# A change to a kernel

A Trainium2 kernel in raw Bass. Each change is traced through the code before it is run; then its result is given, and at the end why.

## The inputs

From the reference program:

~~~python
kernel_name = 'mk_conv_seq_d2_conv_nchw128_03a95c'
~~~

The reference program's inputs, by name, type and shape:

~~~text
x: float32 [32, 128, 64, 64]
L0_conv_od_weight: float32 [4, 128, 1, 3, 3]
L0_conv_fc_w: float32 [16, 128]
L0_conv_bn_gamma: float32 [16]
L0_conv_bn_beta: float32 [16]
L0_conv_bn_mean: float32 [16]
L0_conv_bn_var: float32 [16]
L0_conv_ch_w: float32 [128, 16]
L0_conv_ch_b: float32 [128]
L0_conv_sp_w: float32 [9, 16]
L0_conv_sp_b: float32 [9]
L0_conv_ke_w: float32 [4, 16]
L0_conv_ke_b: float32 [4]
L0_conv_b1_w: float32 [128, 128]
L0_conv_b1_b: float32 [128]
L0_conv_b2_w: float32 [128, 128]
L0_conv_b2_b: float32 [128]
L0_conv_ln_w: float32 [128]
L0_conv_ln_b: float32 [128]
L1_conv_W_in: float32 [128, 512]
L1_conv_conv_w: float32 [256, 2]
L1_conv_conv_b: float32 [256]
L1_conv_W_x: float32 [256, 40]
L1_conv_W_dt: float32 [8, 256]
L1_conv_b_dt: float32 [256]
L1_conv_A_log: float32 [256, 16]
L1_conv_D: float32 [256]
L1_conv_W_out: float32 [256, 128]
L1_conv_gn_gamma: float32 [128]
L1_conv_gn_beta: float32 [128]
~~~

## The kernel

This version passes the check below. Parts that the changes do not touch are left out, as marked.

~~~python
from contextlib import ExitStack
import concourse.bass as bass
import concourse.mybir as mybir
import numpy as np
F32 = mybir.dt.float32
BF16 = mybir.dt.bfloat16
ALU = mybir.AluOpType
ACT = mybir.ActivationFunctionType
AX = mybir.AxisListType
LN_EXP = "natural_log_exp_and_others"
P = 128
H = W = 64
L = H * W
T = 512
CH = L // T
ROWS = T // W
DI = 2
NS = 16
DSUB = P // NS
SUB = 2 * P // DSUB
SLOTS = SUB // 2
QUADS = SUB // 4
R = 8
NDBL = R + 2 * NS
KK = 4
AA = 16
TAPS = 9
HQ = 4
RD = 4
RX = 3
BN_EPS, LN_EPS, GN_EPS = 1e-5, 1e-6, 1e-5
GROUPS = 4
NJ = 4
NQ = NS // NJ
DG = 4
DW = P // DG
QUADS = DI * NQ
NT = QUADS * DG
RA = 3
HQ = 4
NB = 2
PE_XH, PE_Z, PE_DBL, PE_DT, PE_OUT = (1, 2), (3, 5), 7, 10, 18
PE_CONV = (8, 9, 11, 12, 13, 14, 15, 16, 17)
PE_Y, PE_GC, PE_VAR = 19, 24, 27
ACT_XZ, ACT_DBL, ACT_SP, ACT_DT, ACT_OUT = 5, 9, (12, 13, 14), 17, 23
ACT_CONV, ACT_GELU, ACT_SQ, ACT_RSTD = 18, 21, 26, 29
DVE_NORM, DVE_Y1, DVE_DT, DVE_Y0, DVE_GATE = 0, 8, 16, 24, 23
GN_STATS, GN_SUM, GN_MOM, GN_RSTD, GN_SCALE, GN_SILU = 24, 25, 25, 27, 28, 29
GN_ADD = {29: (0, 1, 2), 30: (3, 4, 5), 31: (6, 7)}
def subgroup(i):
    u = i // 2
    return u // 8, 2 * (u % 2) + i % 2, (u % 8) // 2
HURRIED = (15, 31)
BANK = [0, 1, 2]
for tile in range(3, NT):
    BANK.append(BANK[tile - (2 if tile in HURRIED else 4 if tile - 1 in HURRIED else 3)])
AGE = [2 if tile in HURRIED else 4 if (tile - 1) % NT in HURRIED else 3 for tile in range(NT)]
assert all(BANK[tile] == BANK[tile - AGE[tile]] for tile in range(NT))
BY_DVE = (0, 2, 3, 4, 6)
ND, SHARED, SPLIT = len(BY_DVE), 3, 2
PE_SHARED, DVE_SHARED = 6, 8
POOL_CHUNKS, POOL_SLOTS, ATT_CHUNK = (1, 2, 3, 4), (10, 11), CH - 3
ATT_FC, ATT_H, ATT_MM, ATT_SUM, ATT_EXP, ATT_WTS = 24, 25, 26, 28, 29, 31
def slot(q):
    return 1 + q // 2 % 2 if q % 2 else 0
def build_program(nc, a, out):
    B = a["x"].shape[0]
    x_d = a["x"].rearrange("b c h w -> b c (h w)")
    o_d = out.rearrange("b c h w -> b c (h w)")
    dt_d = nc.dram_tensor("dt_d", [2, DI, P, T], F32, kind="Internal").ap()
    dtx_d = nc.dram_tensor("dtx_d", [2, DI, P, T], F32, kind="Internal").ap()
    bc_d = nc.dram_tensor("bc_d", [2, 2 * NS, T], F32, kind="Internal").ap()
    ctx = ExitStack()
    with ctx:
        def sb(name, shape, dt=F32):
            return ctx.enter_context(nc.sbuf_tensor(name, shape, dt))
        def sem(name):
            return ctx.enter_context(nc.semaphore(name))
        names = ["fc_wT", "bn", "ch_wT", "ch_b", "spke_wT", "spke_b", "od", "b1T", "b2T", "vec0", "W_in", "cw_rows",
                 "cb", "Wx", "wdt", "Dv", "Wout", "gn", "ident", "center", "ones", "gblock"]
        early = ["W_in", "cw_rows"]
        w = {n: sb("w_" + n, list(a[n].shape)) for n in names if n not in early}
        Wz = sb("Wz", [P, 2 * P])
        W_taps = sb("W_taps", [P, 2, 2 * P])
        A_neg = sb("A_neg", [P, DI, NQ, DG])
        D_diag = sb("D_diag", [P, DI, P])
        dsum = sb("dsum", [P, DW])
        bsel = sb("bsel", [NDBL + 1, NQ, P])
        part = sb("part", [P, CH])
        bn_s = sb("bn_s", [AA, 4])
        nch_b = sb("nch_b", [P, 1])
        h_att = sb("h_att", [AA, CH + 1])
        hrep = sb("hrep", [AA, P])
        att = sb("att", [P, 40])
        wts = sb("wts", [P, TAPS])
        diag = sb("diag", [P, TAPS, P])
        eps = sb("eps", [P, 3])
        x1 = sb("x1", [P, 1 + L])
        x1n = sb("x1n", [P, 1 + 2 * T])
# ... lines 100 to 102 left out
        gmv = sb("gmv", [P, 6])
        xin = sb("xin", [P, 2, (ROWS + 2) * W])
        gbuf = sb("gbuf", [P, T])
        sq = sb("sq", [P, T])
        ysb = sq
# ... lines 108 to 123 left out
        ps_a = ctx.enter_context(nc.psum_tensor("ps_a", [P, RA, T], F32))
        ps_b = ctx.enter_context(nc.psum_tensor("ps_b", [P, T], F32))
        ps_acc = ctx.enter_context(nc.psum_tensor("ps_acc", [P, T], F32))
        pp = ctx.enter_context(nc.psum_tensor("pp", [P, 3, T], F32))
        def x1_cols(c, shift=0):
            c = c % CH
            return (x1n if c < 2 else x1)[:, 1 - shift + c * T:1 - shift + (c + 1) * T]
        s13, den9 = att[:, 0:13], att[:, 22:31]
        ke, ksum, kmx, ech, chs = att[:, 31:35], att[:, 35:36], att[:, 36:37], att[:, 37:38], att[:, 38:39]
        (w_loaded, image_in, pool_in, pool_done, setup_act, att_pe, att_act, att_dve, att_done, consts_ready,
         batch_done, diag_ready, x_loaded_even, conv_done, y_evac, y12_done, gelu_done, g_done, gc_done, sq_done,
         var_done, rstd_done, x1_done, xh_mm, xh_done, dbl_mm, dbl_done, dt_mm, sp_done, step_done, dt_done, dtx_done,
         z_mm, z_done, exp_done, bsel_mm, bmul_dve, bmul_pool, scan_done, cmul_done, carry_done,
         sum_done, yz_done, out_mm, o_done, gst_done, gmm_done, gmv_done, grs_done, gsc_done, silu_done,
         fin_done, stored, lnv_done, t_done, t2_done, dt_out, dtx_out, bc_out) = [sem(n) for n in (
             "w_loaded image_in pool_in pool_done setup_act att_pe att_act att_dve att_done consts_ready "
             "batch_done diag_ready x_loaded_even conv_done y_evac y12_done gelu_done g_done gc_done sq_done "
             "var_done rstd_done x1_done xh_mm xh_done dbl_mm dbl_done dt_mm sp_done step_done dt_done dtx_done "
             "z_mm z_done exp_done bsel_mm bmul_dve bmul_pool scan_done cmul_done carry_done "
             "sum_done yz_done out_mm o_done gst_done gmm_done gmv_done grs_done gsc_done silu_done "
             "fin_done stored lnv_done t_done t2_done dt_out dtx_out bc_out").split()]
        x_loaded = [x_loaded_even, sem("x_loaded_odd")]
        wait_taken, kept, att_step, a_loaded = sem("wait_taken"), sem("kept"), sem("att_step"), sem("a_loaded")
        first_done = sem("first_done")
        dt_repd = [sem("dt_repd_0"), sem("dt_repd_1")]
        dtx_repd = [sem("dtx_repd_0"), sem("dtx_repd_1")]
        bc_repd = [sem("bc_repd_even"), sem("bc_repd_odd")]
        n_weights = len(names) + 1
        block = ctx.enter_context(nc.Block())
        mm = nc.tensor.matmul
        @block.sync
        def _(sp_e):
            for k in range(CH):
                sp_e.dma_start(o[:, k * T:(k + 1) * T], x_d[0, :, k * T:(k + 1) * T]).then_inc(image_in, 16)
            for n in names:
                sp_e.dma_start(w[n][:], a[n]).then_inc(w_loaded, 16)
            sp_e.dma_start(Wz[:], a["W_in"][:, 2 * P:4 * P]).then_inc(w_loaded, 16)
            def load_pool(b, c):
                sp_e.wait_ge(x1_done, b * CH + c + 2)
                sp_e.sem_inc(wait_taken, 1)
                for k, dst in enumerate((gbuf, sq)):
                    col = (2 * POOL_CHUNKS.index(c) + k) * T
                    sp_e.dma_start(dst[:], x_d[bass.ds(b + 1, 1), :, col:col + T].rearrange("o c l -> (o c) l")
                                   ).then_inc(pool_in, 16)
            def load_x(b, c):
                if not (isinstance(b, int) and b * CH + c < 2):
                    sp_e.wait_ge(x1_done, b * CH + c - 1)
                    sp_e.sem_inc(wait_taken, 1)
                r0, r1 = max(ROWS * (c % CH) - 1, 0), min(ROWS * (c % CH + 1) + 1, H)
                d0 = r0 - (ROWS * (c % CH) - 1)
                sp_e.dma_start(xin[:, c % 2, d0 * W:(d0 + r1 - r0) * W],
                               x_d[bass.ds(b + c // CH, 1), :, r0 * W:r1 * W].rearrange("o c l -> (o c) l")
                               ).then_inc(x_loaded[c % 2], 16)
# ... lines 177 to 221 left out
            def store(b):
                for k in range(4):
                    sp_e.wait_ge(fin_done, b * CH + 2 * (k + 1))
                    sp_e.sem_inc(wait_taken, 1)
                    sp_e.dma_start(o_d[bass.ds(b, 1), :, k * (L // 4):(k + 1) * (L // 4)].rearrange("o c l -> (o c) l"),
                                   o[:, k * (L // 4):(k + 1) * (L // 4)]).then_inc(stored, 16)
            def chunk(b, c, end):
                if c + 2 < end:
                    load_x(b, c + 2)
                if c in POOL_CHUNKS and end > CH:
                    load_pool(b, c)
                if c + 1 < end:
                    spread_bc(b, c + 1)
                    spread_dtx(b, c + 1, 0)
                    spread_dt(b, c + 1, 0)
                    spread_dtx(b, c + 1, 1)
                    spread_dt(b, c + 1, 1)
                if c == CH:
                    store(b)
# ... lines 241 to 255 left out
        def _(pe):
            pe.wait_ge(w_loaded, 16 * n_weights)
            def att_hidden(b):
                pe.wait_ge(pool_done, CH * (b + 1))
                mm(pp[0:AA, 1, 0:CH], w["fc_wT"][:], part[:], start=True, stop=True).then_inc(att_pe, 1)
            def att_heads(b):
                pe.wait_ge(att_act, 3 * b + 2)
                mm(pp[:, 1, 16:18], w["ch_wT"][:], hrep[:, 0:2], start=True, stop=True, skip_group_check=True)
                mm(pp[:, 1, 32:45], hrep[:], w["spke_wT"][:], start=True, stop=True,
                   skip_group_check=True).then_inc(att_pe, 1)
            def conv(b, c, t0, t1):
                taps = [4, 0, 1, 2, 3, 5, 6, 7, 8]
                rows = xin[:, c % 2, :].rearrange("p (r w) -> p r w", w=W)
                acc = pp[:, 2, :].rearrange("p (r w) -> p r w", w=W)
                for n in range(t0, t1):
                    kh, kw = divmod(taps[n], 3)
                    ra, rb = (1 if c % CH == 0 and kh == 0 else 0), (ROWS - 1 if c % CH == CH - 1 and kh == 2 else ROWS)
                    ca, cb = (1 if kw == 0 else 0), (W - 1 if kw == 2 else W)
                    last = mm(acc[:, ra:rb, ca:cb], diag[:, taps[n], :], rows[:, ra + kh:rb + kh, ca + kw - 1:cb + kw - 1],
                              start=(n == 0), stop=(n == TAPS - 1))
                if t1 == TAPS:
                    last.then_inc(conv_done, 1)
            def step_conv(b, c, t0, t1):
                if t0 == 0:
                    pe.wait_ge(x_loaded[c % 2], 16 * (b * (CH // 2) + c // 2 + 1))
                    if c % CH == 0:
                        pe.wait_ge(diag_ready, b + c // CH + 1)
                    if not (isinstance(b, int) and b * CH + c < 2):
                        pe.wait_ge(z_done, 2 * (b * CH + c - 1))
                conv(b, c, t0, t1)
            def step_y(b, c):
                pe.wait_ge(y_evac, b * CH + c + 1)
                if not (isinstance(b, int) and b * CH + c == 0):
                    pe.wait_ge(dt_done, b * CH + c)
                mm(pp[:, 2, :], w["b1T"][:], ysb[:], start=True, stop=True)
                mm(pp[:, 0, :], w["b2T"][:], ysb[:], start=True, stop=True).then_inc(y12_done, 1)
            def step_gc(b, c):
                pe.wait_ge(g_done, b * CH + c + 1)
                mm(pp[:, 2, :], w["center"][:], gbuf[:], start=True, stop=True).then_inc(gc_done, 1)
            def step_var(b, c):
                pe.wait_ge(sq_done, b * CH + c + 1)
                mm(pp[:, 0, :], w["ones"][:], sq[:], start=True, stop=True).then_inc(var_done, 1)
            def step_xh(b, c, d):
                if d == 0:
                    pe.wait_ge(x1_done, b * CH + c + 1)
                    if c == 2:
                        pe.wait_ge(kept, b + 1)
                elif not (isinstance(b, int) and b * CH + c < 3):
                    pe.wait_ge(o_done, b * CH + c - 2)
                mm(pp[:, d, :], W_taps[:, 1, d * P:(d + 1) * P], x1_cols(c), start=True, stop=False)
                mm(pp[:, d, :], W_taps[:, 0, d * P:(d + 1) * P], x1_cols(c, shift=1), start=False,
                   stop=True).then_inc(xh_mm, 1)
            def step_dbl(b, c):
                pe.wait_ge(xh_done, 2 * (b * CH + c + 1))
                if not (isinstance(b, int) and b * CH + c == 0):
                    pe.wait_ge(z_done, 2 * (b * CH + c))
                for d in range(DI):
                    last = mm(pp[0:NDBL, 0, :], w["Wx"][:, d, :], xh[:, c % 2, d, :], start=(d == 0), stop=(d == 1))
                last.then_inc(dbl_mm, 1)
            def step_dt(b, c):
                pe.wait_ge(dbl_done, b * CH + c + 1)
                for d in range(DI):
                    last = mm(pp[:, d, :], w["wdt"][:, d * P:(d + 1) * P], dbl[0:NDBL + 1, c % 2, :], start=True, stop=True)
                last.then_inc(dt_mm, 1)
            def step_z(b, c, d, alone=False):
                if d == 0:
                    pe.wait_ge(x1_done, b * CH + c + 1 + (0 if alone else 1))
                elif not alone:
                    pe.wait_ge(xh_done, 2 * (b * CH + c + 1) + 1)
                mm(pp[:, 2 - 2 * d, :], Wz[:, d * P:(d + 1) * P], x1_cols(c), start=True, stop=True).then_inc(z_mm, 1)
            def step_out(b, c, alone=False):
                pe.wait_ge(yz_done, 2 * (b * CH + c + 1))
                if not alone:
                    pe.wait_ge(dt_done, b * CH + c + 3)
                else:
                    pe.wait_ge(o_done, b * CH + c)
                for d in range(DI):
                    last = mm(pp[:, 1, :], w["Wout"][:, d, :], y[:, d, :], start=(d == 0), stop=(d == 1))
                last.then_inc(out_mm, 1)
            def group_sums(b):
                pe.wait_ge(gst_done, b + 1)
                mm(pp[:, 1, 0:2], w["gblock"][:], gst[:], start=True, stop=True).then_inc(gmm_done, 1)
            def select_b(b, c, q):
                n = (b * CH + c) * ND + BY_DVE.index(q)
                pe.wait_ge(dbl_done, b * CH + c + 1)
                if not (isinstance(n, int) and n == 0):
                    pe.wait_ge(bmul_dve, n)
                mm(ps_b[:], bsel[:, q % NQ, :], dbl[0:NDBL + 1, c % 2, :], start=True, stop=True).then_inc(bsel_mm, 1)
            def sum_states(b, c, q):
                n = (b * CH + c) * QUADS + q
                if q % NQ == 0:
# ... lines 347 to 349 left out
                    pe.wait_ge(xh_done, 2 * (b * CH + c + 1))
                    mm(ps_acc[:], D_diag[:, d, :], xh[:, c % 2, d, :], start=True, stop=False, skip_group_check=True)
                pe.wait_ge(cmul_done, n + 1)
                for g in range(DG):
                    last = mm(ps_acc[DW * g:DW * g + DW, :], dsum[:], hq[:, q % HQ, g, :], start=False,
                              stop=(q % NQ == NQ - 1), skip_group_check=True)
                last.then_inc(sum_done, 1)
            def chunk(b, c, end):
                for u in range(NT):
                    s, g = divmod(u, DG)
                    if g == 0 and s % 2 == 0:
                        if s + 2 < QUADS:
                            select_b(b, c, s + 2)
                        elif c + 1 < end:
                            select_b(b, c + 1, 0)
                    if u == PE_SHARED:
                        select_b(b, c, SHARED)
                    if c + 1 < end:
                        for d in range(DI):
                            if u == PE_XH[d]:
                                step_xh(b, c + 1, d)
                    for d in range(DI):
                        if u == PE_Z[d]:
                            step_z(b, c, d, alone=c + 1 >= end)
                    if g == 2:
                        if s >= 2:
                            sum_states(b, c, s - 2)
                        elif c:
                            sum_states(b, c - 1, s + QUADS - 2)
                    if c and u == PE_OUT:
                        step_out(b, c - 1, alone=c + 1 >= end)
                    if c + 1 < end:
                        if u == PE_DBL:
                            step_dbl(b, c + 1)
                        if u == PE_DT:
                            step_dt(b, c + 1)
                    if c + 2 < end:
                        for k in range(TAPS):
                            if u == PE_CONV[k]:
                                step_conv(b, c + 2, k, k + 1)
                        if u == PE_Y:
                            step_y(b, c + 2)
                        if u == PE_GC:
                            step_gc(b, c + 2)
                        if u == PE_VAR:
                            step_var(b, c + 2)
                    if c == CH and u == GN_SUM:
                        group_sums(b)
                    if c == ATT_CHUNK and end > CH:
                        if u == ATT_FC:
                            pe.wait_ge(o_done, b * CH + c)
                            att_hidden(b + 1)
                        if u == ATT_MM:
                            att_heads(b + 1)
            att_hidden(0)
            att_heads(0)
            step_conv(0, 0, 0, TAPS)
            step_y(0, 0)
            step_gc(0, 0)
            step_var(0, 0)
            step_xh(0, 0, 0)
            step_xh(0, 0, 1)
            step_dbl(0, 0)
            step_dt(0, 0)
            step_conv(0, 1, 0, TAPS)
            step_y(0, 1)
            step_gc(0, 1)
            step_var(0, 1)
            select_b(0, 0, 0)
            chunk(0, 0, CH + 3)
            with pe.Fori(0, B - 1, 1) as b:
                for c in range(1, CH + 1):
                    chunk(b, c, CH + 3)
# ... lines 423 to 430 left out
        def _(act):
            A = nc.scalar.activation
# ... lines 433 to 439 left out
            act.wait_ge(consts_ready, 4)
            A(bn_s[:, 0:1], w["bn"][:, 3:4], ACT.Ln, bias=eps[0:AA, 0:1]).then_inc(setup_act, 1)
            act.wait_ge(setup_act, 1)
            A(bn_s[:, 1:2], bn_s[:, 0:1], ACT.Exp, scale=-0.5).then_inc(setup_act, 1)
            def pool_part(src, k):
                A(src, src, ACT.Identity, scale=1.0 / L, accum_out=part[:, k:k + 1]).then_inc(pool_done, 1)
            def att_relu(b):
                act.wait_ge(att_pe, 2 * b + 1)
                A(h_att[:, 0:CH], pp[0:AA, 1, 0:CH], ACT.Identity, accum_out=h_att[:, CH:CH + 1]).then_inc(att_act, 1)
                act.wait_ge(att_act, 3 * b + 1)
                A(hrep[:], h_att[:, CH:CH + 1].to_broadcast([AA, P]), ACT.Relu, scale=bn_s[:, 2:3],
                  bias=bn_s[:, 3:4]).then_inc(att_act, 1)
            def att_exp(b):
                act.wait_ge(att_dve, 3 * b + 3)
                A(ke, s13[:, 9:13], ACT.Exp, bias=kmx, accum_out=ksum)
                A(pp[:, 1, 48:57], s13[:, 0:9], ACT.Exp, scale=-1.0)
                A(ech, pp[:, 1, 16:17], ACT.Exp, scale=-1.0, bias=nch_b[:]).then_inc(att_act, 1)
            def evac_conv(b, c):
                act.wait_ge(conv_done, b * CH + c + 1)
                A(ysb[:], pp[:, 2, :], ACT.Copy).then_inc(y_evac, 1)
            def gelu(b, c):
                act.wait_ge(y12_done, b * CH + c + 1)
                A(gbuf[:], pp[:, 2, :], ACT.Gelu, bias=w["vec0"][:, 0:1]).then_inc(gelu_done, 1)
            def square(b, c):
                act.wait_ge(gc_done, b * CH + c + 1)
                if not (isinstance(b, int) and b * CH + c < 3):
                    act.wait_ge(o_done, b * CH + c - 2)
                A(sq[:], pp[:, 2, :], ACT.Square).then_inc(sq_done, 1)
            def rstd(b, c):
                act.wait_ge(var_done, b * CH + c + 1)
                A(sq[:], pp[:, 0, :], ACT.Ln, bias=eps[:, 1:2]).then_inc(lnv_done, 1)
                act.wait_ge(lnv_done, b * CH + c + 1)
                A(sq[:], sq[:], ACT.Exp, scale=-0.5).then_inc(rstd_done, 1)
            def silu_xh(b, c, d):
                act.wait_ge(xh_mm, 2 * (b * CH + c) + d + 1)
                A(xh[:, c % 2, d, :], pp[:, d, :], ACT.Silu, bias=w["cb"][:, d:d + 1]).then_inc(xh_done, 1)
            def evac_dbl(b, c):
                act.wait_ge(dbl_mm, b * CH + c + 1)
                if not (isinstance(b, int) and b * CH + c < 2):
                    act.wait_ge(bc_out, 16 * (b * CH + c - 1))
                    act.wait_ge(bsel_mm, (b * CH + c - 1) * ND)
                A(dbl[0:NDBL, c % 2, :], pp[0:NDBL, 0, :], ACT.Copy).then_inc(dbl_done, 1)
            def softplus_tail(b, c, k):
                if k == 0:
                    act.wait_ge(dt_mm, b * CH + c + 1)
                    if not (isinstance(b, int) and b * CH + c == 0):
                        act.wait_ge(dtx_out, 16 * (b * CH + c))
                    A(sp[:], pp[:, 0:2, :], ACT.Abs).then_inc(sp_done, 1)
                else:
                    act.wait_ge(sp_done, 3 * (b * CH + c) + k)
                    if k == 1:
                        A(sp[:], sp[:], ACT.Exp, scale=-1.0).then_inc(sp_done, 1)
                    else:
                        A(sp[:], sp[:], ACT.Ln, bias=1.0).then_inc(sp_done, 1)
            def silu_z(b, c, d):
                act.wait_ge(z_mm, 2 * (b * CH + c) + d + 1)
                A(sz[:, c % 2, d, :], pp[:, 2 - 2 * d, :], ACT.Silu).then_inc(z_done, 1)
            def evac_out(b, c):
                act.wait_ge(out_mm, b * CH + c + 1)
                if c == 0:
                    act.wait_ge(stored, 64 * b + 16)
                A(o[:, c * T:(c + 1) * T], pp[:, 1, :], ACT.Identity, accum_out=osum[:, 0, c:c + 1])
                A(sq[:], pp[:, 1, :], ACT.Square, accum_out=osum[:, 1, c:c + 1]).then_inc(o_done, 1)
            def decay(b, c, i):
                n = (b * CH + c) * NT + i
                q, g = divmod(i, DG)
                if i % (DG * NQ) == 0:
                    act.wait_ge(dt_repd[q // NQ], 16 * NJ * (b * CH + c + 1))
                if not (isinstance(n, int) and n < RA):
                    act.wait_ge(scan_done, n - AGE[i] + 1)
                A(ps_a[:, BANK[i], :], dt_rep[:, q // NQ, g, :], ACT.Exp,
                  scale=A_neg[:, q // NQ, q % NQ, g:g + 1]).then_inc(exp_done, 1)
            def add_carry(b, c, i):
                q, g = divmod(i, DG)
                m = (b * CH + c) * QUADS + q
                if g == 0:
                    if q % 2:
                        act.wait_ge(bmul_pool, (b * CH + c) * (QUADS // 2) + q // 2 + 1)
                    if q in BY_DVE:
                        act.wait_ge(bmul_dve, (b * CH + c) * ND + BY_DVE.index(q) + 1)
                    act.wait_ge(carry_done, m - QUADS + 1)
                act.wait_ge(exp_done, (b * CH + c) * NT + i + 1)
                first = dbx[:, slot(q), g, 0:1]
                A(first, ps_a[:, BANK[i], 0:1], ACT.Identity, scale=carry[:, q, g:g + 1], bias=first).then_inc(first_done, 1)
            def keep_carry(b, c, q):
                n = (b * CH + c) * QUADS + q
                act.wait_ge(scan_done, DG * (n + 1))
                A(carry[:, q, :].unsqueeze(2), hq[:, q % HQ, :, T - 1:T], ACT.Copy).then_inc(carry_done, 1)
            def group_rstd(b):
                act.wait_ge(gmv_done, 3 * b + 3)
                A(gmv[:, 2:3], gmv[:, 2:3], ACT.Ln, bias=eps[:, 2:3]).then_inc(grs_done, 1)
                act.wait_ge(grs_done, 2 * b + 1)
                A(gmv[:, 3:4], gmv[:, 2:3], ACT.Exp, scale=-0.5).then_inc(grs_done, 1)
            def group_silu(b):
                act.wait_ge(gsc_done, 2 * b + 2)
                for k in range(CH):
                    if k >= 2:
                        act.wait_ge(fin_done, CH * b + k - 1)
                    A(pp[:, k % 2, :], o[:, k * T:(k + 1) * T], ACT.Silu, scale=gmv[:, 4:5],
                      bias=gmv[:, 5:6]).then_inc(silu_done, 1)
                act.preload_act_table_set(LN_EXP)
            def evac_dt(b, c):
                act.wait_ge(dtx_done, b * CH + c + 1)
                if not (isinstance(b, int) and b * CH + c == 0):
                    act.wait_ge(dt_out, 16 * (b * CH + c))
                A(dt[:], pp[:, 0:2, :], ACT.Copy).then_inc(dt_done, 1)
            def make_diag(b):
                act.wait_ge(att_done, b + 1)
                for k in range(TAPS):
                    last = A(diag[:, k, :], w["ident"][:], ACT.Identity, scale=wts[:, k:k + 1])
                last.then_inc(diag_ready, 1)
            def keep_first(b):
                act.wait_ge(x1_done, b * CH + 2)
                A(x1[:, 1:1 + 2 * T], x1n[:, 1:1 + 2 * T], ACT.Copy).then_inc(kept, 1)
            def chunk(b, c, end):
                for u in range(NT):
# ... lines 556 to 561 left out
                    if u + 2 < NT:
                        if c % CH and u != ACT_XZ + 1:
                            add_carry(b, c, u + 2)
                    elif c + 1 < end and (c + 1) % CH:
                        add_carry(b, c + 1, u + 2 - NT)
                    if c == CH and u == GN_SILU:
                        rstd(b, c + 2)
                        group_silu(b)
                    if u + RA < NT:
                        decay(b, c, u + RA)
                    elif c + 1 < end:
                        decay(b, c + 1, u + RA - NT)
                    if c and u == ACT_OUT:
                        evac_out(b, c - 1)
                    if c == 1 and u == 0:
                        keep_first(b)
                    if c in POOL_CHUNKS and end > CH and u in POOL_SLOTS:
                        k = POOL_SLOTS.index(u)
                        if k == 0:
                            act.wait_ge(pool_in, 32 * (b * len(POOL_CHUNKS) + c))
                        pool_part((gbuf, sq)[k][:], 2 * POOL_CHUNKS.index(c) + k)
                    if c == ATT_CHUNK and end > CH:
                        if u == ATT_H:
                            att_relu(b + 1)
                        if u == ATT_EXP:
                            att_exp(b + 1)
                    if c == CH - 2 and u == 0 and c + 2 < end:
                        act.wait_ge(conv_done, b * CH + CH)
                        make_diag(b + 1)
# ... lines 591 to 599 left out
                    if c + 1 < end:
# ... lines 601 to 604 left out
                        for k in range(3):
                            if u == ACT_SP[k]:
                                softplus_tail(b, c + 1, k)
                    if c + 2 < end:
                        if u == ACT_CONV:
                            evac_conv(b, c + 2)
                        if u == ACT_GELU:
                            gelu(b, c + 2)
                            act.preload_act_table_set(LN_EXP)
                        if u == ACT_SQ:
                            square(b, c + 2)
                        if u == ACT_RSTD and c != CH:
                            rstd(b, c + 2)
                    if c == CH and u == GN_RSTD:
                        group_rstd(b)
            act.wait_ge(image_in, 16 * CH)
            for k in range(CH):
                pool_part(o[:, k * T:(k + 1) * T], k)
            act.wait_ge(batch_done, 1)
            act.preload_act_table_set(LN_EXP)
            att_relu(0)
            att_exp(0)
            make_diag(0)
            evac_conv(0, 0)
            gelu(0, 0)
            act.preload_act_table_set(LN_EXP)
            square(0, 0)
            rstd(0, 0)
            silu_xh(0, 0, 0)
            silu_xh(0, 0, 1)
            act.preload_act_table_set(LN_EXP)
            evac_dbl(0, 0)
            for k in range(3):
                softplus_tail(0, 0, k)
            evac_dt(0, 0)
            evac_conv(0, 1)
            gelu(0, 1)
            act.preload_act_table_set(LN_EXP)
            square(0, 1)
            rstd(0, 1)
            act.wait_ge(a_loaded, 16 * DI * NJ * 4)
            A(A_neg[:], A_neg[:], ACT.Exp).then_inc(setup_act, 1)
            act.wait_ge(setup_act, 3)
            A(A_neg[:], A_neg[:], ACT.Copy, scale=-1.0).then_inc(setup_act, 1)
            act.wait_ge(setup_act, 4)
            for i in range(RA):
# ... lines 651 to 662 left out
        def _(dve):
# ... lines 664 to 668 left out
            dve.wait_ge(w_loaded, 16 * n_weights)
            v.tensor_reduce(dsum[:].unsqueeze(2), w["ident"][:].rearrange("p (k m) -> p m k", k=NJ), AX.X, ALU.add)
            for m in range(NQ):
                v.tensor_copy(bsel[:, m, :].rearrange("r (j w) -> r j w", j=NJ),
                              w["ident"][0:NDBL + 1, R + NJ * m:R + NJ * m + NJ].unsqueeze(2).to_broadcast([NDBL + 1, NJ, DW]))
            for d in range(DI):
                v.tensor_scalar(D_diag[:, d, :], w["ident"][:], w["Dv"][:, d:d + 1], None, ALU.mult)
            dve.wait_ge(setup_act, 2)
            v.tensor_tensor(bn_s[:, 2:3], bn_s[:, 1:2], w["bn"][:, 0:1], ALU.mult).then_inc(t_done, 1)
            dve.wait_ge(t_done, 1)
            v.tensor_tensor(bn_s[:, 3:4], bn_s[:, 2:3], w["bn"][:, 2:3], ALU.mult).then_inc(t_done, 1)
            dve.wait_ge(t_done, 2)
            v.tensor_tensor(bn_s[:, 3:4], w["bn"][:, 1:2], bn_s[:, 3:4], ALU.subtract)
            v.tensor_scalar(nch_b[:], w["ch_b"][:], -1.0, None, ALU.mult)
            for k in range(2):
                v.tensor_tensor(W_taps[:, k, :], w["W_in"][:, 0:2 * P], w["cw_rows"][:, k, :], ALU.mult)
            v.memset(x1[:, 0:1], 0.0).then_inc(batch_done, 1)
            dve.wait_ge(batch_done, 1)
            def att_sums(b):
                dve.wait_ge(att_pe, 2 * b + 2)
                v.tensor_tensor(s13, pp[:, 1, 32:45], w["spke_b"][:], ALU.add).then_inc(att_dve, 1)
                dve.wait_ge(att_dve, 3 * b + 1)
                v.tensor_reduce(kmx, s13[:, 9:13], AX.X, ALU.max).then_inc(att_dve, 1)
                dve.wait_ge(att_dve, 3 * b + 2)
                v.tensor_scalar(kmx, kmx, -1.0, None, ALU.mult).then_inc(att_dve, 1)
            def att_weights(b):
                acc = pp[:, 1, 64:64 + TAPS]
                dve.wait_ge(att_act, 3 * b + 3)
                v.tensor_scalar(chs, ech, 1.0, ksum, ALU.add, ALU.mult).then_inc(att_step, 1)
                dve.wait_ge(att_step, 7 * b + 1)
                v.tensor_scalar(den9, pp[:, 1, 48:57], 1.0, chs, ALU.add, ALU.mult).then_inc(att_step, 1)
                v.tensor_scalar(acc, w["od"][:, 0, :], ke[:, 0:1], None, ALU.mult).then_inc(att_step, 1)
                dve.wait_ge(att_step, 7 * b + 2)
                v.reciprocal(den9, den9).then_inc(att_step, 1)
                for k in range(1, KK):
                    dve.wait_ge(att_step, 7 * b + 3 + k)
                    v.scalar_tensor_tensor(acc, w["od"][:, k, :], ke[:, k:k + 1], acc, ALU.mult, ALU.add).then_inc(att_step, 1)
                dve.wait_ge(att_step, 7 * b + 7)
                v.tensor_tensor(wts[:], acc, den9, ALU.mult).then_inc(att_done, 1)
            def gate(b, c):
                dve.wait_ge(gelu_done, b * CH + c + 1)
                v.scalar_tensor_tensor(gbuf[:], pp[:, 0, :], w["vec0"][:, 1:2], gbuf[:], ALU.add, ALU.mult).then_inc(g_done, 1)
            def norm(b, c):
                dve.wait_ge(rstd_done, b * CH + c + 1)
                v.scalar_tensor_tensor(pp[:, 2, :], pp[:, 2, :], w["vec0"][:, 2:3], sq[:], ALU.mult, ALU.mult).then_inc(t2_done, 1)
            def add_input(b, c):
                dve.wait_ge(t2_done, b * CH + c + 1)
                v.scalar_tensor_tensor(x1_cols(c), pp[:, 2, :], w["vec0"][:, 3:4],
                                       xin[:, c % 2, W:W + T], ALU.add, ALU.add).then_inc(x1_done, 1)
            def softplus(b, c):
                dve.wait_ge(sp_done, 3 * (b * CH + c + 1))
                v.scalar_tensor_tensor(pp[:, 0:2, :], pp[:, 0:2, :], 0.0, sp[:], ALU.max, ALU.add).then_inc(step_done, 1)
            def dt_x(b, c):
                dve.wait_ge(step_done, b * CH + c + 1)
                v.tensor_tensor(dtx[:], pp[:, 0:2, :], xh[:, c % 2, :, :], ALU.mult).then_inc(dtx_done, 1)
            def y_gate(b, c, d):
                dve.wait_ge(sum_done, (b * CH + c) * QUADS + NQ * (d + 1))
                dve.wait_ge(z_done, 2 * (b * CH + c) + d + 1)
                if d == 0 and not (isinstance(b, int) and b * CH + c == 0):
                    dve.wait_ge(out_mm, b * CH + c)
                v.tensor_tensor(y[:, d, :], ps_acc[:], sz[:, c % 2, d, :], ALU.mult).then_inc(yz_done, 1)
            def weigh_inputs(b, c, q):
                d = q // NQ
                dve.wait_ge(bsel_mm, (b * CH + c) * ND + BY_DVE.index(q) + 1)
                if q % NQ == 0:
                    dve.wait_ge(dtx_repd[d], 16 * NJ * (b * CH + c + 1))
                n = (b * CH + c) * QUADS + q
                if not (isinstance(n, int) and n < 4):
                    dve.wait_ge(scan_done, DG * (n - (3 if q == SHARED else 1)))
                elif n == 2:
                    dve.wait_ge(scan_done, DG)
                m = SPLIT if q == SHARED else DG
                v.tensor_tensor(dbx[:, slot(q), 0:m, :], dtx_rep[:, d, 0:m, :],
                                ps_b[:].unsqueeze(1).to_broadcast([P, m, T]), ALU.mult).then_inc(bmul_dve, 1)
            def scan(b, c, i):
                q, g = divmod(i, DG)
# ... lines 745 to 756 left out
                v.tensor_tensor_scan(hq[:, q % HQ, g, :], ps_a[:, BANK[i], :], dbx[:, slot(q), g, :],
                                     0.0, ALU.mult, ALU.add).then_inc(scan_done, 1)
            def group_stats(b):
                dve.wait_ge(o_done, b * CH + CH)
                v.tensor_reduce(gst[:].unsqueeze(2), osum[:], AX.X, ALU.add).then_inc(gst_done, 1)
            def group_moments(b):
                dve.wait_ge(gmm_done, b + 1)
                v.tensor_scalar(gmv[:, 0:1], pp[:, 1, 0:1], -1.0, None, ALU.mult).then_inc(gmv_done, 1)
                dve.wait_ge(gmv_done, 3 * b + 1)
                v.scalar_tensor_tensor(gmv[:, 2:3], gmv[:, 0:1], gmv[:, 0:1], pp[:, 1, 1:2], ALU.mult,
                                       ALU.subtract).then_inc(gmv_done, 1)
                dve.wait_ge(gmv_done, 3 * b + 2)
                v.tensor_scalar(gmv[:, 2:3], gmv[:, 2:3], -1.0, 0.0, ALU.mult, ALU.max).then_inc(gmv_done, 1)
            def group_scale(b):
                dve.wait_ge(grs_done, 2 * b + 2)
                v.tensor_scalar(gmv[:, 4:5], gmv[:, 3:4], w["gn"][:, 0:1], None, ALU.mult).then_inc(gsc_done, 1)
                dve.wait_ge(gsc_done, 2 * b + 1)
                v.tensor_scalar(gmv[:, 5:6], gmv[:, 0:1], gmv[:, 4:5], w["gn"][:, 1:2], ALU.mult, ALU.add).then_inc(gsc_done, 1)
            def add_residual(b, k):
                s = slice(k * T, (k + 1) * T)
                dve.wait_ge(silu_done, CH * b + k + 1)
                v.tensor_tensor(o[:, s], pp[:, k % 2, :], x1[:, 1 + s.start:1 + s.stop], ALU.add).then_inc(fin_done, 1)
            def chunk(b, c, end):
                for u in range(NT):
                    s, g = divmod(u, DG)
                    scan(b, c, u)
                    if g == 1 and s % 2:
                        if s + 1 < QUADS:
                            weigh_inputs(b, c, s + 1)
                        elif c + 1 < end:
                            weigh_inputs(b, c + 1, 0)
                    if c and u == DVE_Y1:
                        y_gate(b, c - 1, 1)
                    if u == DVE_SHARED:
                        weigh_inputs(b, c, SHARED)
                    if u == DVE_Y0:
                        y_gate(b, c, 0)
                    if c + 1 < end:
                        if u == DVE_NORM:
                            norm(b, c + 1)
                            add_input(b, c + 1)
                        if u == DVE_DT:
                            softplus(b, c + 1)
                            dt_x(b, c + 1)
                    if c + 2 < end:
                        if u == DVE_GATE:
                            gate(b, c + 2)
                    if c == ATT_CHUNK and end > CH:
                        if u == ATT_SUM:
                            att_sums(b + 1)
                        if u == ATT_WTS:
                            att_weights(b + 1)
                    if c == CH:
                        if u == GN_STATS:
                            group_stats(b)
                        if u == GN_MOM:
                            group_moments(b)
                        if u == GN_SCALE:
                            group_scale(b)
                        for k in GN_ADD.get(u, ()):
                            add_residual(b, k)
            att_sums(0)
            att_weights(0)
            gate(0, 0)
            norm(0, 0)
            add_input(0, 0)
            softplus(0, 0)
            dt_x(0, 0)
            gate(0, 1)
            weigh_inputs(0, 0, 0)
            chunk(0, 0, CH + 3)
            with dve.Fori(0, B - 1, 1) as b:
                for c in range(1, CH + 1):
                    chunk(b, c, CH + 3)
            for c in range(1, CH):
                chunk(B - 1, c, CH)
            y_gate(B - 1, CH - 1, 1)
            group_stats(B - 1)
            group_moments(B - 1)
            group_scale(B - 1)
            for k in range(CH):
                add_residual(B - 1, k)
        @block.gpsimd
        def _(pool):
            g = nc.gpsimd
            def weigh_inputs(b, c, q):
                n = (b * CH + c) * QUADS + q
                d = q // NQ
                if q == 1:
                    pool.wait_ge(bc_repd[c % 2], 16 * 2 * NJ * (b * (CH // 2) + c // 2 + 1))
                if q % NQ == 1:
                    pool.wait_ge(dtx_repd[d], 16 * NJ * (b * CH + c + 1))
                if not (isinstance(n, int) and n < 4):
                    pool.wait_ge(scan_done, DG * (n - 3))
                m = SPLIT if q == SHARED else 0
                g.tensor_tensor(dbx[:, slot(q), m:, :], dtx_rep[:, d, m:, :],
                                b_rep[:, c % 2, q % NQ // 2, :].unsqueeze(1).to_broadcast([P, DG - m, T]),
                                ALU.mult).then_inc(bmul_pool, 1)
            def weigh_states(b, c, q):
                n = (b * CH + c) * QUADS + q
                quad = hq[:, q % HQ, :, :]
                pool.wait_ge(carry_done, n + 1)
                g.tensor_tensor(quad, quad, c_rep[:, c % 2, q % NQ, :].unsqueeze(1).to_broadcast([P, DG, T]),
                                ALU.mult).then_inc(cmul_done, 1)
            def chunk(b, c, end):
                for s in range(QUADS):
                    if s % 2 == 0:
                        weigh_inputs(b, c, s + 1)
                    if s:
                        weigh_states(b, c, s - 1)
                    elif c:
                        weigh_states(b, c - 1, QUADS - 1)
# ... lines 869 to 920 left out
def kernel(**inputs):
    import concourse.bacc as _bacc
    from concourse.bass_utils import run_bass_kernel_spmd as _run
    arrays = _layout(inputs)
    nc = _bacc.Bacc("TRN2", target_bir_lowering=False, num_devices=1)
    args = {n: nc.dram_tensor(f"in_{n}", v.shape, mybir.dt.from_np(v.dtype), kind="ExternalInput").ap()
            for n, v in arrays.items()}
    out = nc.dram_tensor("out", arrays["x"].shape, F32, kind="ExternalOutput").ap()
    build_program(nc, args, out)
    r = _run(nc, [{f"in_{n}": v for n, v in arrays.items()}], core_ids=[0])
    return r.results[0]["out"]
~~~

## The check

Each version is built for the chip and then run in the instruction-level simulator with its race detector on. The run must end, and the outputs must be finite and agree with the reference within bounds. A version can fail by a data race, a semaphore race, a deadlock, NaN or inf, wrong values, a read of memory that it has not written, or a refusal by the build. The simulator fills memory that was never written with NaN and refuses most reads of bytes that still belong to an earlier tile.

## Change 1, to the kernel above

~~~diff
--- before.py
+++ after.py
@@ -44,7 +44,8 @@
 PE_Y, PE_GC, PE_VAR = 19, 24, 27
 ACT_XZ, ACT_DBL, ACT_SP, ACT_DT, ACT_OUT = 5, 9, (12, 13, 14), 17, 23
 ACT_CONV, ACT_GELU, ACT_SQ, ACT_RSTD = 18, 21, 26, 29
-DVE_NORM, DVE_Y1, DVE_DT, DVE_Y0, DVE_GATE = 0, 8, 16, 24, 23
+PE_X1, ACT_X1 = 0, 2
+DVE_NORM, DVE_Y1, DVE_DT, DVE_Y0, DVE_GATE = 30, 8, 16, 24, 23
 GN_STATS, GN_SUM, GN_MOM, GN_RSTD, GN_SCALE, GN_SILU = 24, 25, 25, 27, 28, 29
 GN_ADD = {29: (0, 1, 2), 30: (3, 4, 5), 31: (6, 7)}
 def subgroup(i):
@@ -84,6 +85,7 @@
         W_taps = sb("W_taps", [P, 2, 2 * P])
         A_neg = sb("A_neg", [P, DI, NQ, DG])
         D_diag = sb("D_diag", [P, DI, P])
+        cw = sb("cw", [P, P])
         dsum = sb("dsum", [P, DW])
         bsel = sb("bsel", [NDBL + 1, NQ, P])
         part = sb("part", [P, CH])
@@ -145,6 +147,7 @@
         x_loaded = [x_loaded_even, sem("x_loaded_odd")]
         wait_taken, kept, att_step, a_loaded = sem("wait_taken"), sem("kept"), sem("att_step"), sem("a_loaded")
         first_done = sem("first_done")
+        cw_step, scaled, x1_mm = sem("cw_step"), sem("scaled"), sem("x1_mm")
         dt_repd = [sem("dt_repd_0"), sem("dt_repd_1")]
         dtx_repd = [sem("dtx_repd_0"), sem("dtx_repd_1")]
         bc_repd = [sem("bc_repd_even"), sem("bc_repd_odd")]
@@ -295,6 +298,10 @@
             def step_var(b, c):
                 pe.wait_ge(sq_done, b * CH + c + 1)
                 mm(pp[:, 0, :], w["ones"][:], sq[:], start=True, stop=True).then_inc(var_done, 1)
+            def step_x1(b, c):
+                pe.wait_ge(scaled, b * CH + c + 1)
+                mm(pp[:, 2, :], cw[:], gbuf[:], start=True, stop=False)
+                mm(pp[:, 2, :], w["ident"][:], xin[:, c % 2, W:W + T], start=False, stop=True).then_inc(x1_mm, 1)
             def step_xh(b, c, d):
                 if d == 0:
                     pe.wait_ge(x1_done, b * CH + c + 1)
@@ -364,6 +371,8 @@
                             select_b(b, c + 1, 0)
                     if u == PE_SHARED:
                         select_b(b, c, SHARED)
+                    if u == PE_X1 and c + 1 < end:
+                        step_x1(b, c + 1)
                     if c + 1 < end:
                         for d in range(DI):
                             if u == PE_XH[d]:
@@ -403,10 +412,14 @@
                             att_heads(b + 1)
             att_hidden(0)
             att_heads(0)
+            pe.wait_ge(cw_step, 1)
+            mm(pp[:, 2, 0:P], w["center"][:], cw[:], start=True, stop=True).then_inc(cw_step, 1)
+            pe.wait_ge(cw_step, 3)
             step_conv(0, 0, 0, TAPS)
             step_y(0, 0)
             step_gc(0, 0)
             step_var(0, 0)
+            step_x1(0, 0)
             step_xh(0, 0, 0)
             step_xh(0, 0, 1)
             step_dbl(0, 0)
@@ -469,7 +482,12 @@
                 act.wait_ge(var_done, b * CH + c + 1)
                 A(sq[:], pp[:, 0, :], ACT.Ln, bias=eps[:, 1:2]).then_inc(lnv_done, 1)
                 act.wait_ge(lnv_done, b * CH + c + 1)
-                A(sq[:], sq[:], ACT.Exp, scale=-0.5).then_inc(rstd_done, 1)
+                A(pp[:, 2, :], sq[:], ACT.Exp, scale=-0.5).then_inc(rstd_done, 1)
+            def evac_x1(b, c):
+                act.wait_ge(x1_mm, b * CH + c + 1)
+                if c % CH == 2 and not (isinstance(b, int) and b * CH + c < CH):
+                    act.wait_ge(fin_done, CH * b)
+                A(x1_cols(c), pp[:, 2, :], ACT.Identity, bias=w["vec0"][:, 3:4]).then_inc(x1_done, 1)
             def silu_xh(b, c, d):
                 act.wait_ge(xh_mm, 2 * (b * CH + c) + d + 1)
                 A(xh[:, c % 2, d, :], pp[:, d, :], ACT.Silu, bias=w["cb"][:, d:d + 1]).then_inc(xh_done, 1)
@@ -571,6 +589,8 @@
                         decay(b, c, u + RA)
                     elif c + 1 < end:
                         decay(b, c + 1, u + RA - NT)
+                    if u == ACT_X1 and c + 1 < end:
+                        evac_x1(b, c + 1)
                     if c and u == ACT_OUT:
                         evac_out(b, c - 1)
                     if c == 1 and u == 0:
@@ -621,6 +641,8 @@
             for k in range(CH):
                 pool_part(o[:, k * T:(k + 1) * T], k)
             act.wait_ge(batch_done, 1)
+            act.wait_ge(cw_step, 2)
+            A(cw[:], pp[:, 2, 0:P], ACT.Copy).then_inc(cw_step, 1)
             act.preload_act_table_set(LN_EXP)
             att_relu(0)
             att_exp(0)
@@ -630,6 +652,7 @@
             act.preload_act_table_set(LN_EXP)
             square(0, 0)
             rstd(0, 0)
+            evac_x1(0, 0)
             silu_xh(0, 0, 0)
             silu_xh(0, 0, 1)
             act.preload_act_table_set(LN_EXP)
@@ -682,6 +705,7 @@
             v.tensor_scalar(nch_b[:], w["ch_b"][:], -1.0, None, ALU.mult)
             for k in range(2):
                 v.tensor_tensor(W_taps[:, k, :], w["W_in"][:, 0:2 * P], w["cw_rows"][:, k, :], ALU.mult)
+            v.tensor_scalar(cw[:], w["ident"][:], w["vec0"][:, 2:3], None, ALU.mult).then_inc(cw_step, 1)
             v.memset(x1[:, 0:1], 0.0).then_inc(batch_done, 1)
             dve.wait_ge(batch_done, 1)
             def att_sums(b):
@@ -708,13 +732,9 @@
             def gate(b, c):
                 dve.wait_ge(gelu_done, b * CH + c + 1)
                 v.scalar_tensor_tensor(gbuf[:], pp[:, 0, :], w["vec0"][:, 1:2], gbuf[:], ALU.add, ALU.mult).then_inc(g_done, 1)
-            def norm(b, c):
+            def scale_gate(b, c):
                 dve.wait_ge(rstd_done, b * CH + c + 1)
-                v.scalar_tensor_tensor(pp[:, 2, :], pp[:, 2, :], w["vec0"][:, 2:3], sq[:], ALU.mult, ALU.mult).then_inc(t2_done, 1)
-            def add_input(b, c):
-                dve.wait_ge(t2_done, b * CH + c + 1)
-                v.scalar_tensor_tensor(x1_cols(c), pp[:, 2, :], w["vec0"][:, 3:4],
-                                       xin[:, c % 2, W:W + T], ALU.add, ALU.add).then_inc(x1_done, 1)
+                v.tensor_tensor(gbuf[:], pp[:, 2, :], gbuf[:], ALU.mult).then_inc(scaled, 1)
             def softplus(b, c):
                 dve.wait_ge(sp_done, 3 * (b * CH + c + 1))
                 v.scalar_tensor_tensor(pp[:, 0:2, :], pp[:, 0:2, :], 0.0, sp[:], ALU.max, ALU.add).then_inc(step_done, 1)
@@ -792,15 +812,14 @@
                     if u == DVE_Y0:
                         y_gate(b, c, 0)
                     if c + 1 < end:
-                        if u == DVE_NORM:
-                            norm(b, c + 1)
-                            add_input(b, c + 1)
                         if u == DVE_DT:
                             softplus(b, c + 1)
                             dt_x(b, c + 1)
                     if c + 2 < end:
                         if u == DVE_GATE:
                             gate(b, c + 2)
+                        if u == DVE_NORM:
+                            scale_gate(b, c + 2)
                     if c == ATT_CHUNK and end > CH:
                         if u == ATT_SUM:
                             att_sums(b + 1)
@@ -818,11 +837,11 @@
             att_sums(0)
             att_weights(0)
             gate(0, 0)
-            norm(0, 0)
-            add_input(0, 0)
+            scale_gate(0, 0)
             softplus(0, 0)
             dt_x(0, 0)
             gate(0, 1)
+            scale_gate(0, 1)
             weigh_inputs(0, 0, 0)
             chunk(0, 0, CH + 3)
             with dve.Fori(0, B - 1, 1) as b:
~~~

### Trace

1. The diff in order, facts only.
 - Constants: `PE_X1, ACT_X1 = 0, 2`; `DVE_NORM` goes from 0 to 30.
 - SBUF: new `cw` [P, P] fp32, 512 bytes per partition.
 - Semaphores: `cw_step`, `scaled`, `x1_mm`.
 - PE: new `step_x1` into `pp` bank 2, called at u = 0 and in the prologue; a setup matmul of `center` and `cw` into `pp[:, 2, 0:P]` after `att_heads(0)`.
 - ACT: `rstd` now writes bank 2; new `evac_x1` takes over `x1_done`, with a `fin_done` wait; a copy into `cw` before `att_relu(0)`.
 - DVE: writes the first `cw`; `norm` and `add_input` go, `scale_gate` rewrites `gbuf`; the prologue gets two `scale_gate` calls.

2. Algebra. DVE writes diag(w) into `cw`. PE forms center.T @ diag(w), and ACT copies it back to `cw`. `step_x1` then gives cw.T @ gbuf = diag(w) center @ (g * rstd). The value of `rstd` comes from the `ones` matmul; if that makes it equal over partitions, it commutes with centering. The `ident` matmul adds `xin[:, c % 2, W:W + T]`, and the bias `vec0[:, 3:4]` comes in the evacuation. This agrees with the old expression. The contents of `ones` and `center` come from `_layout`, which is left out.

3. Operands. `cw` is SBUF fp32 and 128 columns fit bank 2. `scale_gate` has one PSUM input and one SBUF input, which the Trainium skill's PSUM page permits for the Vector engine. ACT reads and writes PSUM as fp32. The first matmul of `step_x1` has `start=True`, the second `start=False`, same region. All legal.

4. Who writes `cw`, and in what count? DVE, after `dve.wait_ge(w_loaded, 16 * n_weights)`, increments `cw_step` to 1. PE waits for 1 and its matmul takes it to 2. ACT waits for 2 and its copy takes it to 3. PE waits for 3. Taken alone the chain is ordered and each value has one producer. The position of each wait on its own queue remains to be traced.

5. Prologue queues for that chain.
 - PE: `att_hidden(0)`, then `att_heads(0)`, then `pe.wait_ge(cw_step, 1)` and the matmul that makes `cw_step` 2.
 - ACT: the `pool_part` calls, `act.wait_ge(batch_done, 1)`, `act.wait_ge(cw_step, 2)`, the copy, the table preload, then `att_relu(0)`.
 - DVE: `cw_step` to 1, `batch_done` to 1, then `att_sums(0)`, which waits for `att_pe` 2.

6. Can PE reach its matmul? `att_hidden(0)` waits for `pool_done` 8, which ACT supplies before its new wait, so `att_pe` becomes 1. `att_heads(0)` begins with `pe.wait_ge(att_act, 3 * b + 2)`, which is 2 for b = 0. The increments of `att_act` stand in `att_relu` (two) and `att_exp` (one), both ACT code. `att_relu(0)` follows `act.wait_ge(cw_step, 2)` on ACT. Hence `att_act` is 0 while ACT stands there.

7. Can ACT get past it otherwise? `cw_step` has three increments in the whole kernel: DVE's one, the PE matmul's, and ACT's own copy, which sits behind the wait. DVE gives 1 and no more. The second must come from PE, behind `att_heads(0)`. So ACT waits for PE at `cw_step` 1 of 2, and PE waits for ACT at `att_act` 0 of 2. DVE stops at `att_pe` 1 of 2. Engines run their own streams in program order, so nothing issues later work past these waits. The cycle closes on every schedule.

8. Might the left-out ACT lines before `consts_ready` (433 to 439) raise `att_act`? The wait values `3 * b + 1`, `3 * b + 2`, `3 * b + 3` account for exactly the three printed increments per batch, so an extra one would upset `act.wait_ge(att_act, 3 * b + 1)`. The cycle stands on printed lines.

9. Remaining places: bank 2 in the steady loop. `rstd(b, c + 2)` at ACT 29 overwrites what `square` read on the same engine, after `var_done`. `scale_gate` at DVE 30 waits for `rstd_done`; `step_x1` at PE 0 waits for `scaled`; `evac_x1` at ACT 2 waits for `x1_mm`; `step_z` d = 0 at PE 3 waits for `x1_done` b*8 + c + 2. For b = 0, c = 1 that is 3, the evacuation of chunk 2. Ordered.

10. `gbuf` lives longer now. Its last reader is `step_x1(c + 1)`. `load_pool` waits for `x1_done` b*8 + c + 2, which follows that matmul. `gelu(c + 2)` waits for `y12_done`, issued on PE after it, and the skill's PE page says matmuls complete in program order. No overlap.

11. Removed DVE order between `add_residual` and the next write of `x1` and of banks 0 and 1. For chunk 2 of batch b, `evac_x1` waits for `fin_done` 8*b, all eight residuals of batch b-1. `step_xh` d = 0 waits for the resulting `x1_done` 8*b + 3 before it writes bank 0, and d = 1 follows it. This closes the moved dependency, the last batch included. The new reads of `x1` by `add_residual` come behind `silu_done`, which ACT raises after its `x1` writes.

12. Does the loop add a second cycle? At chunk 8, ACT u = 29 runs `rstd(b, 10)` before `group_silu`, so DVE u = 30 finds `rstd_done` and then drains residuals 3 to 5. PE u = 1 waits for ACT u = 2, which waits for PE u = 0 only. No cycle there on the printed lines.

13. Weighing. The data movement of the steady loop appears ordered, but execution should not reach it. The prologue cycle between `act.wait_ge(cw_step, 2)` and `pe.wait_ge(att_act, 2)` is certain and comes before the first convolution. The forecast is a hang with PE, ACT and DVE all stopped in the prologue.

Verdict before the run: it deadlocks (chance of passing: 2 in 100).

### Result

The version deadlocked.

~~~text
DeadlockException: Deadlock detected!
simulate(): machine quiescent with 41 timeline(s) still parked — deadlock:
  core 0 I-10882: parked on SemWait { wait: SyncWait { sync_type: semaphore, id: 172, ant_name: Some("bc_repd_even"), wait_mode: sem_ge_imm, wait_value: Some(128), wait_reg: None }, receive_overhead_ns: 8 }
  core 0 I-1289: parked on SemWait { wait: SyncWait { sync_type: semaphore, id: 106, ant_name: Some("att_act"), wait_mode: sem_ge_imm, wait_value: Some(2), wait_reg: None }, receive_overhead_ns: 29 }
  core 0 I-3343: parked on SemWait { wait: SyncWait { sync_type: semaphore, id: 165, ant_name: Some("cw_step"), wait_mode: sem_ge_imm, wait_value: Some(2), wait_reg: None }, receive_overhead_ns: 8 }
[cut]
~~~

## Trying a fix

Steps 6 and 7 found this cycle: I-3343 is ACT's `cw_step` wait at 2, I-1289 is PE's `att_act` wait at 2. The repair must let ACT run `att_relu(0)` first, so its `cw` copy moves behind `att_exp(0)`. The message is cut.

~~~diff
--- before.py
+++ after.py
@@ -642,9 +642,9 @@
                 pool_part(o[:, k * T:(k + 1) * T], k)
             act.wait_ge(batch_done, 1)
-            act.wait_ge(cw_step, 2)
-            A(cw[:], pp[:, 2, 0:P], ACT.Copy).then_inc(cw_step, 1)
             act.preload_act_table_set(LN_EXP)
             att_relu(0)
             att_exp(0)
+            act.wait_ge(cw_step, 2)
+            A(cw[:], pp[:, 2, 0:P], ACT.Copy).then_inc(cw_step, 1)
             make_diag(0)
             evac_conv(0, 0)
~~~

`att_relu(0)` now raises `att_act` to 2, so `att_heads(0)` issues, DVE supplies `att_dve`, and the PE matmul raises `cw_step` to 2 without needing `att_exp(0)`. The copy makes it 3 before any convolution writes bank 2. No count or space changes. The risk is a second fault in the steady loop, which has not run yet; its waits on `scaled`, `x1_mm` and `fin_done` trace as ordered, so passing is likely. Chance of passing: 86 in 100.

The patched version passed the check.

The pass confirms that the cycle was the only thing that stopped this version in the simulator; the patched version was not run on a chip. The patch cures the fault and keeps the whole change. "The repair must let ACT run `att_relu(0)` first" is too strong: on the printed lines, moving PE's `pe.wait_ge(cw_step, 1)` and its matmul ahead of `att_heads(0)` also opens the circle. The copy now follows the attention exponentials.

## Why change 1 failed

A wait may not stand, on its own engine, before an increment that the producer of the awaited count needs first. The rule comes from the code. The Trainium skill's architecture overview says each engine has its own instruction stream and synchronizes only through semaphores, so a chip would hang too (not run). Before the change ACT had no wait on PE ahead of `att_relu(0)`, which kept the attention chain open.

The trace in hindsight. Steps 6 and 7 decided it. One clause is too narrow: step 12 says that ACT u = 2 waits for PE u = 0 only, yet for chunk 2 of every batch after the first `evac_x1` also waits for `fin_done` from DVE, as step 11 states. This does not touch the verdict. Step 8 inferred from wait values that the left-out ACT lines add no `att_act` increment; the parked wait for 2 agrees with that, though by itself it shows only that `att_act` stayed below 2. Step 2 left the contents of `ones` and `center` open because `_layout` is not printed. Its sentence "This agrees with the old expression" also needs `center` to equal its transpose: `step_gc` gave center.T @ g, while `step_x1` applies center itself. The patched version's pass shows that the outputs agree with the reference within bounds for the tested inputs. Steps 9 to 12 found the steady loop ordered, partly beside left-out lines of `chunk` and `scan`; that pass agrees with them in the simulator only.

To carry over. When a setup product is passed between engines through new semaphore waits in a prologue, list each engine's waits and increments in issue order and check that no new wait stands before an increment that its producer's queue needs first.
